# A change to a kernel

A Trainium2 kernel in Tile. Each change is traced through the code before it is run; then its result is given, and at the end why.

## The inputs

From the reference program:

~~~python
kernel_name = 'mk_perceiver_d1_seqx_r2_7116a6'
~~~

The reference program's inputs, by name, type and shape:

~~~text
x: float32 [1, 512, 512]
ctx_1024: float32 [1, 8192, 512]
L0_xattn_gamma_x: float32 [512]
L0_xattn_beta_x: float32 [512]
L0_xattn_gamma_l: float32 [512]
L0_xattn_beta_l: float32 [512]
L0_xattn_Wq: float32 [512, 512]
L0_xattn_Wkv: float32 [512, 1024]
L0_xattn_Wo: float32 [512, 512]
L0_attn_Wq: float32 [8, 512, 512]
L0_attn_bq: float32 [8, 512]
L0_attn_Wk: float32 [8, 512, 512]
L0_attn_bk: float32 [8, 512]
L0_attn_Wv: float32 [8, 512, 512]
L0_attn_bv: float32 [8, 512]
L0_attn_Wo: float32 [8, 512, 512]
L0_attn_bo: float32 [8, 512]
L0_attn_ln1_s: float32 [8, 512]
L0_attn_ln1_b: float32 [8, 512]
L0_attn_Wf1: float32 [8, 512, 2048]
L0_attn_bf1: float32 [8, 2048]
L0_attn_Wf2: float32 [8, 2048, 512]
L0_attn_bf2: float32 [8, 512]
L0_attn_ln2_s: float32 [8, 512]
L0_attn_ln2_b: float32 [8, 512]
L0_ffn_controller: float32 [512, 16, 4]
L0_ffn_f1: float32 [512, 16, 4, 64]
L0_ffn_f2: float32 [16, 4, 64, 512]
L0_ffn_bias: float32 [16, 4, 64]
~~~

## The kernel

This version passes the check below.

~~~python
from contextlib import ExitStack
import concourse.bass as bass
import concourse.tile as tile
from concourse import mybir
from concourse._compat import with_exitstack
from concourse.masks import make_identity
F32 = mybir.dt.float32
I32 = mybir.dt.int32
AF = mybir.ActivationFunctionType
ALU = mybir.AluOpType
AX = mybir.AxisListType
PSUM = bass.MemoryType.PSUM
DRAM = bass.MemoryType.DRAM
P = 128
D = 512
DC = D // P
T = 512
TT = T // P
CTX = 8192
BLK = 512
NBLK = CTX // BLK
SPT = 4
NT = NBLK // SPT
NCHUNK = (CTX + T) // P
HD = 64
NPAIR = 4
NL = 8
DFF = 2048
NF = DFF // P
GS = 16
NG = T // GS
NES = 64
SCALE = HD**-0.5
C_GX, C_BX, C_GL, C_BL = 0, 4, 8, 12
C_BQ, C_BK, C_BV = 16, 48, 80
C_BF1 = 112
C_EB = C_BF1 + NL * NF
NCOL = C_EB + NES // 2
R_BO, R_S1, R_B1, R_BF2, R_S2, R_B2 = range(6)
K_ROT, K_MASK, K_GM, K_TIE, K_PICK = 0, 128, 640, 648, 664
NSQ = NES * (P // GS) // P
NC = 664
NK = NC + NSQ * P
@with_exitstack
def perceiver_kernel(
    ctx: ExitStack, tc: tile.TileContext, x, cx, wq_x, wkv_x, wo_x, wq, wk, wv, wo, wf1, wf2,
    ctrl, f1, f2, cols, rows, consts, trig, out,
):
    nc = tc.nc
    def pool(name, bufs, space=None, stack=ctx):
        kw = {} if space is None else {"space": space}
        return stack.enter_context(tc.tile_pool(name=name, bufs=bufs, **kw))
    cpool = pool("const", 1)
    res = pool("res", 1)
    small = pool("small", 4)
    BIGW = DC * 512
    def big_tile(p, name):
        return p.tile([P, BIGW], F32, tag="big", name=name)
    ident = cpool.tile([P, P], F32, name="ident")
    make_identity(nc, ident)
    x_sb = res.tile([P, TT, D], F32, name="x_sb")
    col = cpool.tile([P, NCOL], F32, name="col")
    nc.sync.dma_start(out=col, in_=cols)
    cst = cpool.tile([P, NC], F32, name="cst")
    nc.sync.dma_start(out=cst, in_=consts[:, :NC])
    def rsqrt_of(var, n, eps):
        ve = small.tile([P, n], F32, tag=f"ve{n}", name="ve")
        nc.vector.tensor_scalar(ve, var, eps, None, ALU.add)
        yi = small.tile([P, n], I32, tag=f"yi{n}", name="yi")
        nc.vector.tensor_scalar(yi, ve.bitcast(I32), 1, None, ALU.logical_shift_right)
        vh = small.tile([P, n], F32, tag=f"vh{n}", name="vh")
        nc.vector.tensor_scalar(vh, ve, -0.5, None, ALU.mult)
        yg = small.tile([P, n], I32, tag=f"yg{n}", name="yg")
        nc.vector.tensor_scalar(yg, yi, -1.0, float(0x5F3759DF), ALU.mult, ALU.add)
        y = yg.bitcast(F32)
        for _ in range(3):
            t = small.tile([P, n], F32, tag=f"nt{n}", name="nt")
            if n == 1:
                nc.vector.scalar_tensor_tensor(t, y, y, vh, ALU.mult, ALU.mult)
            else:
                nc.vector.tensor_tensor(t, y, y, ALU.mult)
                nc.vector.tensor_tensor(t, t, vh, ALU.mult)
            y2 = small.tile([P, n], F32, tag=f"ny{n}", name="ny")
            nc.vector.scalar_tensor_tensor(y2, t, 1.5, y, ALU.add, ALU.mult)
            y = y2
        return y
    def moments(src, n):
        mv = small.tile([P, n, 2], F32, tag=f"mv{n}", name="mv")
        for i in range(n):
            st = small.tile([P, 6], F32, tag="st", name="st")
            nc.vector.bn_stats(st, src[:, i, :])
            nc.vector.bn_aggr(mv[:, i, :], st)
        return mv
    def normalize(dst, src, n, eps):
        mv = moments(src, n)
        r = rsqrt_of(mv[:, :, 1], n, eps)
        for i in range(n):
            nc.vector.tensor_scalar(
                dst[:, i, :], src[:, i, :], mv[:, i, 0:1], r[:, i : i + 1], ALU.subtract, ALU.mult
            )
    def weights(p, src, name):
        w = big_tile(p, name)[:, : DC * 512].rearrange("p (c f) -> p c f", c=DC)
        nc.sync.dma_start(out=w, in_=src.rearrange("(c p) f -> p c f", p=P))
        return w
    xa = ExitStack()
    xpool = pool("xattn", 1, stack=xa)
    cbp = pool("x_rows", 4, stack=xa)
    xnp = pool("x_feat", 4, stack=xa)
    kvp = pool("x_kv", 24, stack=xa)
    sp = pool("x_s", 17, stack=xa)
    tmp = pool("x_tmp", 1, stack=xa)
    ps_s = pool("ps_s", 3, PSUM, stack=xa)
    ps_j = pool("ps_j", 2, PSUM, stack=xa)
    ps_m = pool("ps_m", 1, PSUM, stack=xa)
    ps_o = pool("ps_o", 1, PSUM, stack=xa)
    xa.enter_context(tc.manual_schedule(engines={nc.tensor.engine}))
    def rows_tile(name):
        return cbp.tile([P, D], F32, tag="rows", name=name)
    def kv_tile(name):
        return kvp.tile([P, BLK], F32, tag="kv", name=name)
    def bank(name, shape=None):
        return ps_j.tile(shape or [P, BLK], F32, tag="j", name=name)
    def load_rows(tiles, src):
        for t, dst in enumerate(tiles):
            nc.sync.dma_start(out=dst, in_=src[t * P : (t + 1) * P, :])
    mvs, roots = {}, {}
    def moments_of(b, t):
        if t == 0:
            mvs[b] = small.tile([P, TT, 2], F32, tag="mvx", name="mvx")
        st = small.tile([P, 6], F32, tag="st", name="st")
        nc.vector.bn_stats(st, rows_of[b][t])
        nc.vector.bn_aggr(mvs[b][:, t, :], st)
    def roots_of(b):
        roots[b] = rsqrt_of(mvs[b][:, :, 1], TT, 1e-5)
    def centre(b, t):
        src = rows_of[b][t]
        nc.vector.tensor_scalar(
            src, src, mvs[b][:, t, 0:1], roots[b][:, t : t + 1], ALU.subtract, ALU.mult
        )
    def normalizing(b):
        yield from ((moments_of, b, t) for t in range(TT))
        yield (roots_of, b)
        yield from ((centre, b, t) for t in range(TT))
    lat = [rows_tile(f"lat{t}") for t in range(TT)]
    load_rows(lat, x)
    wqx = [kv_tile(f"wqx{c}") for c in range(DC)]
    load_rows(wqx, wq_x)
    wkv = xpool.tile([P, DC, 2 * D], F32, tag="wkv", name="wkv")
    nc.sync.dma_start(out=wkv, in_=wkv_x.rearrange("(c p) f -> p c f", p=P))
    ones = cpool.tile([P, HD], F32, name="ones")
    nc.gpsimd.memset(ones, 1.0)
    qT = xpool.tile([P, NPAIR, T], F32, tag="qT", name="qT")
    oT = [xpool.tile([P, 2, T], F32, tag=f"oT{p}", name=f"oT{p}") for p in range(2)]
    oT += [x_sb[:, 2 * i : 2 * i + 2, :] for i in range(2)]
    H2 = HD // 2
    k_sb, v_sb, xT, part, rows_of, trigs = {}, {}, {}, {}, {}, {}
    def transpose_rows(b, dc, gcol, bcol):
        tiles = rows_of[b]
        pt = bank("pt")
        for t in range(TT):
            nc.tensor.transpose(pt[:, t * P : (t + 1) * P], tiles[t][:, dc * P : (dc + 1) * P], ident)
        xT[b, dc] = xnp.tile([P, BLK], F32, tag="xn", name="xn")
        nc.scalar.activation(
            xT[b, dc], pt, AF.Identity,
            bias=col[:, bcol + dc : bcol + dc + 1], scale=col[:, gcol + dc : gcol + dc + 1],
        )
    def keys_of(b, j):
        pk = bank("pk")
        for dc in range(DC):
            nc.tensor.matmul(
                pk, wkv[:, dc, j * P : (j + 1) * P], xT[b, dc], start=(dc == 0), stop=(dc == DC - 1)
            )
        half = j % 2
        if half == 0:
            for c in ("cos0", "sin0", "sin1", "cos1"):
                part[c] = tmp.tile([P, BLK], F32, tag=c, name=c)
        if b == 0:
            nc.scalar.copy(part["cos" + str(half)], pk)
        else:
            for i, c in enumerate(("cos", "sin")):
                nc.vector.tensor_tensor(part[c + str(half)], pk, trigs[b][:, i, :], ALU.mult)
        if half == 0:
            return
        lo, hi = part["cos0"], part["cos1"]
        if b:
            nc.gpsimd.tensor_tensor(lo, lo, part["sin1"], ALU.subtract)
            nc.gpsimd.tensor_tensor(hi, hi, part["sin0"], ALU.add)
        for p in (j - 1, j):
            k_sb[b, p] = kv_tile(f"k{b}_{p}")
            for h in range(2):
                src = slice((p % 2 * 2 + h) * H2, (p % 2 * 2 + h + 1) * H2)
                for i, half_of in enumerate((lo, hi)):
                    o = h * HD + i * H2
                    nc.sync.dma_start(out=k_sb[b, p][o : o + H2, :], in_=half_of[src, :])
    def values_of(b, t):
        pv = bank("pv")
        for dc in range(DC):
            nc.tensor.matmul(
                pv, xT[b, dc][:, t * P : (t + 1) * P], wkv[:, dc, D:], start=(dc == 0), stop=(dc == DC - 1)
            )
        for p in range(NPAIR):
            if t == 0:
                v_sb[b, p] = kv_tile(f"v{b}_{p}")
            nc.scalar.copy(v_sb[b, p][:, t * P : (t + 1) * P], pv[:, p * P : (p + 1) * P])
    wo_last, x_last = [], []
    def fetch_block(b):
        rows_of[b] = [rows_tile(f"cb{t}") for t in range(TT)]
        load_rows(rows_of[b], cx[(b - 1) * BLK : b * BLK, :])
        trigs[b] = xpool.tile([P, 2, BLK], F32, tag="trig", name="tg", bufs=1)
        nc.sync.dma_start(out=trigs[b], in_=trig[:, b - 1])
    def normalize_block(b):
        for f, *a in normalizing(b):
            f(*a)
    def fetch_last():
        wo_last.extend(rows_tile(f"wo{p}") for p in range(NPAIR))
        load_rows(wo_last, wo_x)
    rows_of[0] = lat
    normalize_block(0)
    normalize_block(0)
    for dc in range(DC):
        transpose_rows(0, dc, C_GL, C_BL)
    fetch_block(1)
    for p in range(NPAIR):
        pk = bank("pq")
        for dc in range(DC):
            nc.tensor.matmul(
                pk, wqx[dc][:, p * P : (p + 1) * P], xT[0, dc], start=(dc == 0), stop=(dc == DC - 1)
            )
        nc.vector.tensor_scalar(qT[:, p, :], pk, SCALE, None, ALU.mult)
    for j in range(DC):
        keys_of(0, j)
        values_of(0, j)
    normalize_block(1)
    STEP = 3
    units, met, k = [], [0] * NPAIR, 0
    while min(met) < NCHUNK:
        p = k % NPAIR
        upto = min(NCHUNK, int(5 + STEP * k)) if k else 4
        if upto > met[p]:
            units.append((p, met[p], upto))
            met[p] = upto
        k += 1
    size = [c1 - c0 for p, c0, c1 in units]
    last_of = {p: max(u for u in range(len(units)) if units[u][0] == p) for p in range(NPAIR)}
    steps = [(u, i) for u, n in enumerate(size) for i in range(n)]
    end = [sum(size[: u + 1]) - 1 for u in range(len(units))]
    todo = {}
    def at(s, f, *a):
        todo.setdefault(s, []).append((f, a))
    need = {}
    for s, (u, i) in enumerate(steps):
        need.setdefault((units[u][1] + i) // TT, s)
    begin = 0
    for b in range(1, NBLK + 1):
        work = [(0.55, transpose_rows, b, dc, C_GX, C_BX) for dc in range(DC)]
        work.append((0.0, fetch_block, b + 1) if b < NBLK else (0.0, fetch_last))
        ahead = list(normalizing(b + 1)) if b < NBLK else []
        for f, j in zip((keys_of, keys_of, values_of, keys_of, keys_of, values_of, values_of, values_of),
                        (0, 1, 0, 2, 3, 1, 2, 3)):
            work.append((3.47, f, b, j))
            if len(work) > 7:
                work += [(0.0, *ahead.pop(0)) for _ in range(min(2, len(ahead)))]
        stop = max(begin + 1, need[b] - 1)
        total, done = sum(c[0] for c in work), 0.0
        for c, f, *a in work:
            at(begin + min(int(done / total * (stop - begin)), stop - begin - 1), f, *a)
            done += c
        begin = stop
    scores, mx, mrow, alpha, mbc, es, po = {}, {}, {}, {}, {}, {}, {}
    def score(u, i):
        p, c0, c1 = units[u]
        b, o = divmod((c0 + i) * P, BLK)
        pc = [ps_s.tile([P, T], F32, tag="s", name="pc") for h in range(2)]
        for h in range(2):
            hs = slice(h * HD, (h + 1) * HD)
            nc.tensor.matmul(pc[h], k_sb[b, p][hs, o : o + P], qT[hs, p, :], start=True, stop=True)
        sc = scores[u, i] = sp.tile([P, 2, T], F32, tag="s", name="sc")
        for h in range(2):
            nc.scalar.copy(sc[:, h, :], pc[h])
            if i == 1:
                if h == 0:
                    mx[u] = xpool.tile([P, 2, T], F32, tag="mx", name="mx")
                nc.vector.tensor_tensor(mx[u][:, h, :], pc[h], scores[u, 0][:, h, :], ALU.max)
            elif i:
                nc.vector.tensor_tensor(mx[u][:, h, :], pc[h], mx[u][:, h, :], ALU.max)
    def maxima(u):
        p = units[u][0]
        new = small.tile([P, 2 * TT], F32, tag="mrow", name="mrow", bufs=8)
        for h in range(2):
            pt = bank("pmx", [P, TT, P])
            for qc in range(TT):
                nc.tensor.transpose(pt[:, qc, :], mx[u][:, h, qc * P : (qc + 1) * P], ident)
            nc.vector.tensor_reduce(new[:, h * TT : (h + 1) * TT], pt, AX.X, ALU.max)
        if p in mrow:
            nc.vector.tensor_tensor(new, new, mrow[p], ALU.max)
            a = alpha[u] = small.tile([P, 2 * TT], F32, tag="alpha", name="alpha", bufs=4)
            nc.vector.tensor_tensor(a, mrow[p], new, ALU.subtract)
            nc.scalar.activation(a, a, AF.Exp)
        mrow[p] = new
    def maxima_rows(u):
        mbc[u] = ps_m.tile([P, 2, T], F32, tag="m", name="mbc")
        m = mrow[units[u][0]]
        for c in range(2 * TT):
            h, qc = divmod(c, TT)
            nc.tensor.transpose(
                mbc[u][:, h, qc * P : (qc + 1) * P], m[:, c : c + 1].to_broadcast([P, P]), ident
            )
    def shrink(u):
        p = units[u][0]
        pa = bank("pa")
        for qc in range(TT):
            for h in range(2):
                c = h * TT + qc
                nc.tensor.matmul(
                    pa[h * HD : (h + 1) * HD, qc * P : (qc + 1) * P],
                    alpha[u][:, c : c + 1].to_broadcast([P, HD]), ident,
                    start=True, stop=True,
                )
        nc.vector.tensor_tensor(
            oT[p], oT[p], pa.unsqueeze(1).to_broadcast([P, 2, T]), ALU.mult
        )
    def exponentials(u, i):
        sc = scores[u, i]
        nc.vector.tensor_tensor(sc, sc, mbc[u], ALU.subtract)
        nc.scalar.activation(sc, sc, AF.Exp)
        if i == 1:
            es[u] = xpool.tile([P, 2, T], F32, tag="es", name="es")
            nc.gpsimd.tensor_tensor(es[u], scores[u, 0], sc, ALU.add)
        elif i:
            nc.gpsimd.tensor_tensor(es[u], es[u], sc, ALU.add)
    def weigh(u, i):
        p, c0, c1 = units[u]
        b, t = divmod(c0 + i, TT)
        if i == 0:
            if u in alpha:
                shrink(u)
            po[u] = ps_o.tile([P, T], F32, tag="o", name="po")
        for h in range(2):
            nc.tensor.matmul(
                po[u][h * HD : (h + 1) * HD, :],
                v_sb[b, p][:, t * P + h * HD : t * P + (h + 1) * HD],
                scores[u, i][:, h, :], start=(i == 0), stop=(i == c1 - c0 - 1),
            )
        if i == c1 - c0 - 1:
            gather(oT[p][:, 0, :], po[u], u)
    outT = {}
    def gather(dst, src, u):
        if u in alpha:
            nc.vector.tensor_tensor(dst, src, dst, ALU.add)
        else:
            nc.scalar.copy(dst, src)
    def sums(u):
        p = units[u][0]
        pd = bank("pd")
        for h in range(2):
            nc.tensor.matmul(pd[h * HD : (h + 1) * HD, :], ones, es[u][:, h, :], start=True, stop=True)
        gather(oT[p][:, 1, :], pd, u)
        if u == last_of[p]:
            outT[p] = kv_tile(f"out{p}")
            nc.vector.reciprocal(oT[p][:, 1, :], oT[p][:, 1, :])
            nc.vector.tensor_tensor(outT[p], oT[p][:, 0, :], oT[p][:, 1, :], ALU.mult)
    for u, n in enumerate(size):
        at(end[u], maxima, u)
        span = size[u + 1] if u + 1 < len(size) else n
        for i in range(n):
            s = end[u] + 2 + i * span // n
            at(s, exponentials, u, i)
            at(s + 2, weigh, u, i)
        at(end[u] + 1 + span + 2, sums, u)
    rank = {exponentials: 3, maxima: 2, maxima_rows: 4, weigh: 5, sums: 6}
    for u in range(len(size)):
        at(end[u] + 1, maxima_rows, u)
    for s in range(max(todo) + 1):
        if s < len(steps):
            score(*steps[s])
        for f, a in sorted(todo.get(s, []), key=lambda e: rank.get(e[0], 1)):
            f(*a)
    x_last.extend(xnp.tile([P, D], F32, tag="xn", name="xl") for t in range(TT))
    load_rows(x_last, x)
    for t in range(TT):
        pc = bank("pc")
        for p in range(NPAIR):
            nc.tensor.matmul(
                pc, outT[p][:, t * P : (t + 1) * P], wo_last[p], start=(p == 0), stop=(p == NPAIR - 1)
            )
        nc.vector.tensor_tensor(x_sb[:, t, :], pc, x_last[t], ALU.add)
    xa.close()
    big = pool("big", 2 * NT)
    fc_ = pool("f_c", 1)
    w_c = fc_.tile([P, DC, NES], F32, name="w_c")
    nc.sync.dma_start(out=w_c, in_=ctrl.rearrange("(c p) e -> p c e", p=P))
    pick = fc_.tile([NES, NSQ, P], F32, name="pick")
    nc.sync.dma_start(
        out=pick, in_=consts[:NES, K_PICK : K_PICK + NSQ * P].rearrange("s (q r) -> s q r", q=NSQ)
    )
    def transpose_into(dst, src, t, space, tag):
        pt = space.tile([P, DC, P], F32, tag=tag, name="pt")
        for dc in range(DC):
            nc.tensor.transpose(pt[:, dc, :], src[:, dc * P : (dc + 1) * P], ident)
        nc.scalar.copy(dst[:, :, t * P : (t + 1) * P], pt)
    with ExitStack() as s_:
        mm = pool("ps_mm", 5, PSUM, stack=s_)
        acc = pool("ps_acc", 3, PSUM, stack=s_)
        cpl = pool("s_cur", 2, stack=s_)
        rpool = pool("s_rows", 1, stack=s_)
        qkv = pool("s_qkv", 2, stack=s_)
        fea = pool("s_fea", 4, stack=s_)
        hpool = pool("s_h", NF, stack=s_)
        H = T // 2
        EARLY = 5
        ncol = rpool.tile([P, C_BV - C_BQ], F32, name="ncol")
        nc.vector.tensor_scalar(ncol, col[:, C_BQ:C_BV], -1.0, None, ALU.mult)
        def elu1(ps, c, e, accum=None):
            m = qkv.tile([P, T], F32, name="m")
            nc.scalar.activation(m, ps, AF.Relu, bias=ncol[:, c - C_BQ : c - C_BQ + 1], scale=-1.0)
            r = qkv.tile([P, T], F32, name="r")
            nc.scalar.activation(r, ps, AF.Relu, bias=col[:, c : c + 1])
            nc.scalar.activation(m, m, AF.Exp, scale=-1.0)
            nc.vector.scalar_tensor_tensor(m, m, -1.0, r, ALU.add, ALU.add)
            if accum is None:
                nc.gpsimd.tensor_scalar(e, m, 1.0, None, ALU.add)
            else:
                nc.vector.tensor_scalar(e, m, 1.0, None, ALU.add, ALU.add, accum_out=accum)
        def feature(ps, w, c0, xT, t0=0, n=T):
            for dc in range(DC):
                nc.tensor.matmul(
                    ps[:, t0 : t0 + n], w[:, dc, c0 : c0 + P], xT[:, dc, t0 : t0 + n],
                    start=(dc == 0), stop=(dc == DC - 1),
                )
        def features(chunks, xT, late, done):
            held = [(mm.tile([P, T], F32, tag="mm", name="ps"), *c) for c in chunks[:EARLY]]
            for t0 in (0, H):
                for i, (ps, w, c0) in enumerate(held):
                    feature(ps, w, c0, xT, t0, H)
                    if t0:
                        done(i, ps)
                if not t0:
                    for t, src in late:
                        transpose_into(xT, src, t, acc, "acc")
            for i, (w, c0) in enumerate(chunks[EARLY:], EARLY):
                ps = mm.tile([P, T], F32, tag="mm", name="ps")
                feature(ps, w, c0, xT)
                done(i, ps)
        def residual(ps, old, bias, mv, i, t):
            g = qkv.tile([P, D], F32, tag="g", name="g", bufs=4)
            nc.vector.tensor_tensor(g, ps, bias, ALU.add)
            nc.scalar.activation(g, g, AF.Gelu_apprx_tanh)
            nc.vector.tensor_tensor(g, g, old[:, t, :], ALU.add)
            st = small.tile([P, 6], F32, tag="st", name="st")
            nc.vector.bn_stats(st, g)
            nc.vector.bn_aggr(mv[:, i, :], st)
            return g
        def norm(g, mv, r, i, new, scale, shift, t):
            nc.vector.scalar_tensor_tensor(g, g, mv[:, i, 0:1], scale, ALU.subtract, ALU.mult)
            nc.vector.scalar_tensor_tensor(new[:, t, :], g, r[:, i : i + 1], shift, ALU.mult, ALU.add)
        cur = cpl.tile([P, TT, D], F32, tag="cur", name="cur0")
        curT = cpl.tile([P, DC, T], F32, tag="curT", name="curT0")
        normalize(cur, x_sb, TT, 1e-5)
        late = []
        for t in range(TT):
            transpose_into(curT, cur[:, t, :], t, acc, "acc")
        s_.enter_context(tc.manual_schedule(engines={nc.tensor.engine}))
        for l in range(NL):
            w_k = weights(big, wk[l], f"wk{l}")
            w_q = weights(big, wq[l], f"wq{l}")
            w_v = weights(big, wv[l], f"wv{l}")
            w_o = weights(big, wo[l], f"wo{l}")
            w_1 = [weights(big, wf1[l][:, i * 512 : (i + 1) * 512], f"w1_{l}_{i}") for i in range(4)]
            w_2 = [weights(big, wf2[l][i * 512 : (i + 1) * 512, :], f"w2_{l}_{i}") for i in range(4)]
            row = []
            for i in range(6):
                rt = rpool.tile([P, D], F32, tag="row", name=f"row{l}_{i}", bufs=9)
                nc.scalar.dma_start(out=rt, in_=rows[l, i].partition_broadcast(P))
                row.append(rt)
            kf, ksum, y, vt = {}, {}, {}, {}
            def taken(i, ps):
                ac = i % DC
                if i < DC:
                    kf[ac] = fea.tile([P, T], F32, tag="k", name="kf")
                    ksum[ac] = small.tile([P, 1], F32, tag="ksum", name="ksum")
                    elu1(ps, C_BK + l * DC + ac, kf[ac], ksum[ac])
                elif i < 2 * DC:
                    qf = fea.tile([P, T], F32, tag="q", name="qf", bufs=2)
                    elu1(ps, C_BQ + l * DC + ac, qf)
                    y[ac] = fea.tile([P, T], F32, tag="y", name="y")
                    nc.vector.tensor_scalar(y[ac], qf, ksum[ac], 1e-6, ALU.mult, ALU.add)
                    nc.vector.reciprocal(y[ac], y[ac])
                    nc.gpsimd.tensor_tensor(y[ac], qf, y[ac], ALU.mult)
                else:
                    c = C_BV + l * DC + ac
                    kvs = small.tile([P, 1], F32, tag="kvs", name="kvs")
                    nc.vector.scalar_tensor_tensor(
                        kf[ac], ps, col[:, c : c + 1], kf[ac], ALU.add, ALU.mult, accum_out=kvs
                    )
                    nc.vector.tensor_scalar(y[ac], y[ac], kvs, None, ALU.mult)
                    vt[ac] = y[ac]
            chunks = [(w, ac * P) for w in (w_k, w_q, w_v) for ac in range(DC)]
            features(chunks, curT, late, taken)
            mid = cpl.tile([P, TT, D], F32, tag="cur", name="mid")
            midT = cpl.tile([P, DC, T], F32, tag="curT", name="midT")
            for t0 in (0, 2):
                po = [acc.tile([P, D], F32, tag="acc", name=f"po_{l}_{t0 + i}") for i in range(2)]
                cuts = (0, DC - 1, DC) if t0 == 0 else (0, DC)
                for a0, a1 in zip(cuts, cuts[1:]):
                    for i in range(2):
                        ts = slice((t0 + i) * P, (t0 + i + 1) * P)
                        for ac in range(a0, a1):
                            nc.tensor.matmul(
                                po[i], vt[ac][:, ts], w_o[:, ac, :], start=(ac == 0), stop=(ac == DC - 1)
                            )
                mv = small.tile([P, 2, 2], F32, tag="mv2", name="mv")
                g = [residual(po[i], cur, row[R_BO], mv, i, t0 + i) for i in range(2)]
                r = rsqrt_of(mv[:, :, 1], 2, 1e-6)
                for i in range(2):
                    norm(g[i], mv, r, i, mid, row[R_S1], row[R_B1], t0 + i)
            for t in range(2):
                transpose_into(midT, mid[:, t, :], t, acc, "acc")
            late = [(t, mid[:, t, :]) for t in (2, 3)]
            hT = {}
            def hidden(fc, ps):
                hT[fc] = hpool.tile([P, T], F32, tag="h", name="h")
                c = C_BF1 + l * NF + fc
                nc.scalar.activation(hT[fc], ps, AF.Gelu_apprx_tanh, bias=col[:, c : c + 1])
            features([(w_1[fc // 4], (fc % 4) * P) for fc in range(NF)], midT, late, hidden)
            cur = cpl.tile([P, TT, D], F32, tag="cur", name="cur")
            curT = cpl.tile([P, DC, T], F32, tag="curT", name="curT") if l + 1 < NL else None
            for t in range(TT):
                pf = acc.tile([P, D], F32, tag="acc", name="pf")
                for fc in range(NF):
                    nc.tensor.matmul(
                        pf, hT[fc][:, t * P : (t + 1) * P], w_2[fc // 4][:, fc % 4, :],
                        start=(fc == 0), stop=(fc == NF - 1),
                    )
                mv = small.tile([P, 1, 2], F32, tag="mv1", name="mv")
                g = residual(pf, mid, row[R_BF2], mv, 0, t)
                norm(g, mv, rsqrt_of(mv[:, :, 1], 1, 1e-6), 0, cur, row[R_S2], row[R_B2], t)
                if l + 1 < NL and t and t < 3:
                    transpose_into(curT, cur[:, t - 1, :], t - 1, acc, "acc")
            late = [(t, cur[:, t, :]) for t in (2, 3)]
        for t in range(TT):
            nc.vector.tensor_tensor(x_sb[:, t, :], x_sb[:, t, :], cur[:, t, :], ALU.add)
    with ExitStack() as f_:
        mm = pool("ps_mmf", 4, PSUM, stack=f_)
        acc = pool("ps_accf", 4, PSUM, stack=f_)
        fp = pool("f", 1, stack=f_)
        ft = pool("f_t", 3, stack=f_)
        fb = pool("f_b", 10, stack=f_)
        w_f1 = [weights(big, f1[:, i * 512 : (i + 1) * 512], f"f1_{i}") for i in range(8)]
        z = big_tile(fb, "z").rearrange("p (t d) -> p t d", t=TT)
        zT = big_tile(fb, "zT").rearrange("p (c t) -> p c t", c=DC)
        perm = fp.tile([NES, T], F32, name="perm")
        selT = [big_tile(fb, f"selT{dc}").rearrange("p (e g) -> p e g", e=NES) for dc in range(DC)]
        w_f2 = [weights(fb if i < 4 else big, f2[i * 512 : (i + 1) * 512, :], f"f2_{i}") for i in range(8)]
        GT = P // GS
        for t in range(TT):
            ts = slice(t * P, (t + 1) * P)
            normalize(z[:, t : t + 1], x_sb[:, t : t + 1], 1, 1e-5)
            transpose_into(zT, z[:, t, :], t, mm, "mm")
            pl = mm.tile([NES, P], F32, tag="mm", name="pl")
            for dc in range(DC):
                nc.tensor.matmul(pl, w_c[:, dc, :], zT[:, dc, ts], start=(dc == 0), stop=(dc == DC - 1))
            lg = ft.tile([NES, GT, GS], F32, name="lg")
            nc.vector.tensor_tensor(
                lg, pl.rearrange("p (g s) -> p g s", s=GS),
                cst[:NES, K_TIE : K_TIE + GS].unsqueeze(1).to_broadcast([NES, GT, GS]), ALU.add,
            )
            gm = ft.tile([NES, GT], F32, name="gm")
            nc.vector.tensor_reduce(gm, lg, AX.X, ALU.max)
            nc.vector.tensor_tensor(
                perm[:, ts].rearrange("p (g s) -> p g s", s=GS), lg,
                gm.unsqueeze(2).to_broadcast([NES, GT, GS]), ALU.is_equal,
            )
            pp = mm.tile([P, NES], F32, tag="mm", name="pp")
            nc.tensor.transpose(pp, perm[:, ts], ident[:NES, :NES])
            bd = ft.tile([P, NES, GT], F32, name="bd")
            nc.vector.tensor_tensor(
                bd, pp.unsqueeze(2).to_broadcast([P, NES, GT]),
                cst[:, K_GM : K_GM + GT].unsqueeze(1).to_broadcast([P, NES, GT]), ALU.mult,
            )
            for dc in range(DC):
                psl = mm.tile([P, NES, GT], F32, tag="mm", name="psl")
                nc.tensor.matmul(
                    psl.rearrange("p e g -> p (e g)"), z[:, t, dc * P : (dc + 1) * P],
                    bd.rearrange("p e g -> p (e g)"), start=True, stop=True,
                )
                eng = nc.scalar.copy if dc % 2 else nc.vector.tensor_copy
                eng(selT[dc].rearrange("p e (g t) -> p e g t", t=TT)[:, :, :, t], psl)
        px = []
        for q in range(NSQ):
            pe = mm.tile([P, T], F32, tag="mm", name="pe")
            nc.tensor.matmul(pe, pick[:, q, :], perm, start=True, stop=True)
            px.append(fp.tile([P, T], F32, name=f"px{q}"))
            nc.vector.tensor_tensor(px[q], pe, cst[:, K_MASK : K_MASK + T], ALU.mult)
        NPR = NES // 2
        PB = 512 // NG
        inn = fp.tile([P, NPR, NG], F32, name="inn")
        it2 = [big_tile(fb, f"it2_{q}").rearrange("p (t d) -> p t d", t=TT) for q in range(NSQ)]
        for bk in range(NPR // PB):
            pi = mm.tile([P, PB, NG], F32, tag="mm", name="pi")
            for k in range(PB):
                for e in range(2):
                    es = 2 * (bk * PB + k) + e
                    for dc in range(DC):
                        nc.tensor.matmul(
                            pi[e * HD : (e + 1) * HD, k, :],
                            w_f1[es // 8][:, dc, (es % 8) * HD : (es % 8 + 1) * HD],
                            selT[dc][:, es, :], start=(dc == 0), stop=(dc == DC - 1),
                        )
            dst = inn[:, bk * PB : (bk + 1) * PB, :]
            bcol = col[:, C_EB + bk * PB : C_EB + (bk + 1) * PB]
            nc.vector.tensor_tensor(dst, pi, bcol.unsqueeze(2).to_broadcast([P, PB, NG]), ALU.add)
            nc.vector.tensor_scalar(dst, dst, 0.0, None, ALU.max)
        for o in range(NES // 8):
            pis = [mm.tile([P, D], F32, tag="mm", name=f"pis{e}") for e in range(2)]
            for k in range(4):
                for e in range(2):
                    hs = slice(e * HD, (e + 1) * HD)
                    nc.tensor.matmul(
                        pis[e][k * NG : (k + 1) * NG, :], inn[hs, 4 * o + k, :], w_f2[o][hs, k, :],
                        start=True, stop=True,
                    )
            for e in range(2):
                it = ft.tile([P, D], F32, name="it", bufs=6)
                (nc.scalar.copy if e else nc.vector.tensor_copy)(it, pis[e])
                j = 2 * (o % 2) + e
                for t in range(TT):
                    (nc.sync if e else nc.gpsimd).dma_start(
                        out=it2[o // 2][j * NG : (j + 1) * NG, t, :],
                        in_=it.rearrange("(r t) d -> t r d", t=TT)[t],
                    )
        po = [acc.tile([P, D], F32, tag="acc", name=f"po_f{t}") for t in range(TT)]
        for q in range(NSQ):
            for t in range(TT):
                nc.tensor.matmul(
                    po[t], px[q][:, t * P : (t + 1) * P], it2[q][:, t, :], start=(q == 0), stop=(q == NSQ - 1)
                )
        for t in range(TT):
            y = ft.tile([P, D], F32, name="y")
            nc.vector.tensor_tensor(y, po[t], x_sb[:, t, :], ALU.add)
            nc.sync.dma_start(out=out[t * P : (t + 1) * P, :], in_=y)
def _constants():
    import numpy as np
    f = np.float32
    c = np.zeros((P, NK), f)
    for m in range(P):
        lo = m % HD < HD // 2
        c[m + HD // 2 if lo else m - HD // 2, K_ROT + m] = -1.0 if lo else 1.0
    rows = np.arange(P)
    c[:, K_MASK : K_MASK + T] = np.arange(T)[None, :] // GS % (P // GS) == rows[:, None] % (P // GS)
    c[:, K_GM : K_GM + P // GS] = np.arange(P // GS)[None, :] == rows[:, None] // GS
    c[:, K_TIE : K_TIE + GS] = np.linspace(0.0, 1e-6, GS).astype(f)
    j, k = rows // NG, rows % NG // (P // GS)
    for q in range(NSQ):
        c[8 * (2 * q + j // 2) + j % 2 + 2 * k, K_PICK + q * P + rows] = 1.0
    inv = (f(1.0) / np.power(f(10000.0), np.arange(0, HD, 2, dtype=f) / f(HD))).astype(f)
    theta = np.arange(CTX, dtype=f)[None, :] * inv[rows % (HD // 2)][:, None]
    trig = np.stack([np.cos(theta), np.sin(theta)], 1).astype(f)
    trig = trig.reshape(P, 2, NBLK, BLK).transpose(0, 2, 1, 3)
    return c, np.ascontiguousarray(trig)
def kernel(**inputs):
    import numpy as np
    import concourse.bacc as bacc
    from concourse.bass_utils import run_bass_kernel_spmd
    a = {k: np.asarray(v) for k, v in inputs.items()}
    xa, at, ff = ({k[len(s):]: v for k, v in a.items() if k.startswith(s)} for s in ("L0_xattn_", "L0_attn_", "L0_ffn_"))
    def by_feature(v):
        return v.reshape(-1, P).T
    cols = np.concatenate(
        [by_feature(v) for v in (
            xa["gamma_x"], xa["beta_x"], xa["gamma_l"], xa["beta_l"],
            at["bq"], at["bk"], at["bv"], at["bf1"], ff["bias"],
        )], axis=1,
    )
    rows = np.stack([at[k] for k in ("bo", "ln1_s", "ln1_b", "bf2", "ln2_s", "ln2_b")], axis=1)
    consts, trig = _constants()
    halves = np.arange(D).reshape(2, 4, 2, HD // 2).transpose(0, 2, 1, 3).reshape(D)
    halves = np.concatenate([halves, D + np.arange(D)])
    send = {
        "x": a["x"].reshape(T, D), "cx": a["ctx_1024"].reshape(CTX, D),
        "wq_x": xa["Wq"], "wkv_x": xa["Wkv"][:, halves], "wo_x": xa["Wo"],
        "wq": at["Wq"], "wk": at["Wk"], "wv": at["Wv"], "wo": at["Wo"], "wf1": at["Wf1"], "wf2": at["Wf2"],
        "ctrl": ff["controller"].reshape(D, NES), "f1": ff["f1"].reshape(D, NES * HD),
        "f2": ff["f2"].reshape(NES * HD, D),
        "cols": cols, "rows": rows, "consts": consts, "trig": trig,
    }
    nc = bacc.Bacc("TRN2", target_bir_lowering=False, num_devices=1)
    arrays, args = {}, []
    for name, v in send.items():
        v = np.ascontiguousarray(v)
        arrays[f"in_{name}"] = v
        args.append(
            nc.dram_tensor(f"in_{name}", v.shape, mybir.dt.from_np(v.dtype), kind="ExternalInput").ap()
        )
    out = nc.dram_tensor("out_0", (T, D), F32, kind="ExternalOutput")
    args.append(out.ap())
    with tile.TileContext(nc) as tc:
        perceiver_kernel(tc, *args)
    r = run_bass_kernel_spmd(nc, [arrays], core_ids=[0])
    return r.results[0]["out_0"].reshape(1, T, D)
~~~

## The check

Each version is built for the chip and then run in the instruction-level simulator with its race detector on. The run must end, and the outputs must be finite and agree with the reference within bounds. A version can fail by a data race, a semaphore race, a deadlock, NaN or inf, wrong values, a read of memory that it has not written, or a refusal by the build. The simulator fills memory that was never written with NaN and refuses most reads of bytes that still belong to an earlier tile. Tile gives a tile its slot at its first write; tiles of one tag take their slots in the order in which the code first writes them, while other ready work may be reordered; a deadlock over slots is found when the kernel is built. The race detector takes semaphore waits and drains, with what follows from them, as order. Queue order serves between TensorE's matmuls and transposes, except in the row-tile case below; on another engine it does not order a compute instruction's write after an earlier compute instruction's read, whatever the distance. It also counts as data races, when nothing orders them, two engines on one PSUM bank and 32-partition quadrant, reads included; two matmuls from different row tiles of one tiling mode into one bank and quadrant; and two Pool instructions in which different Q7 cores both read or both write the same 16 partitions, the cores being counted from each operand's start partition. A wait on an engine's compute instruction covers its earlier compute instructions. Most reads of SBUF or PSUM bytes last written under another tensor's name are refused, padding included.

## Change 1, to the kernel above

~~~diff
--- before.py
+++ after.py
@@ -107,7 +107,7 @@
     cbp = pool("x_rows", 4, stack=xa)
     xnp = pool("x_feat", 4, stack=xa)
     kvp = pool("x_kv", 24, stack=xa)
-    sp = pool("x_s", 17, stack=xa)
+    sp = pool("x_s", 18, stack=xa)
     tmp = pool("x_tmp", 1, stack=xa)
     ps_s = pool("ps_s", 3, PSUM, stack=xa)
     ps_j = pool("ps_j", 2, PSUM, stack=xa)
@@ -231,11 +231,11 @@
         keys_of(0, j)
         values_of(0, j)
     normalize_block(1)
-    STEP = 3
+    STEP = 3.5
     units, met, k = [], [0] * NPAIR, 0
     while min(met) < NCHUNK:
         p = k % NPAIR
-        upto = min(NCHUNK, int(5 + STEP * k)) if k else 4
+        upto = min(NCHUNK, int(2 + STEP * k)) if k else 4
         if upto > met[p]:
             units.append((p, met[p], upto))
             met[p] = upto
~~~

### Trace

1. The hunks.
   - `sp = pool("x_s", 18, ...)`: one more [P, 2, 512] F32 slot (4096 B) for tag "s".
   - `STEP = 3.5` with `int(2 + STEP * k)`: moves the borders in `units`, and with them `size`, `end`, `need`, and the steps at which `keys_of`, `values_of`, `weigh` and `sums` are issued. Affected tags include "s", "kv" (24 slots) and "j" (2 PSUM banks).

2. Space, in bytes.
   - const 4512, res 8192, small about 3584.
   - xattn: wkv 16384, qT 8192, oT 8192, trig, mx and es 12288.
   - rows 8192, xn 8192, kv 49152, s 73728, tmp 8192.
   - The sum is about 208800. The Trainium skill's SBUF page leaves about 208 KiB (212992), so it fits. PSUM is unchanged: 3 + 2 + 2 + 1 = 8 banks.

3. Units.
   - Upper ends are 4, 5, 9, 12, 16, 19, 23, 26, 30, 33, 37, ..., 65, 68, 68, 68, 68.
   - Sizes are 4, 5, 9, 12, 12, then 14 for units 5 to 19, then 10, 7, 3. The total is 272 = 4*68, so every chunk is covered once. No unit has size 1, so `es[u]` and `mx[u]` always exist.

4. Do 18 "s" slots suffice?
   - `weigh` of item i falls n + 3 + floor(i*span/n) - i steps after its score.
   - For 14/14 that is 17; for 12→14 at i=11 it is 16; for 9→12 at i=8 it is 14. The maximum of 17 is below 18, so this tag closes.

5. Is each block projected before use?
   - `need[b]` is 8, 17, 38, 53, 67, 82, 96, 111 for b = 1..8.
   - Work for b ends by `stop = need[b] - 1`, so b=8 is spread over 95..110. No key is read before it is written.

6. Does tag "kv" keep up? Each block takes 8 tiles, from block 1 on in first-write order K0 K1, V0..V3, K2 K3. A K tile lives to the last score of its block and pair, a V tile to the last `weigh`.
   - Block 5: K2 and K3 at step 59 need 24 earlier releases, and 24 exist (v30 at 57, k22 at 58). Exact.
   - Block 6: the V tiles at step 70 need 30, and 29 exist. The 30th is k33, released by score 73. One "j" bank stays held until then, and the other serves `keys_of(6, 2)` and `sums(5)` at 72. If slots come from the free pool, this survives.
   - Block 7: the V tiles at 85 need 38, and 35 exist. The rest arrive at 87, 90 and 91. `values_of(7, 1)` at 90 holds the second bank, but score 91 needs no "j" bank and frees k50. It survives.

7. Block 8, by `begin + int(done / total * 15)`: `values_of(8, 0)` at 99, `(8, 1)` at 104, `(8, 2)` at 106.
   - V3 of block 8 is "kv" tile 64 + 2 + 4 = 70, so it needs 46 releases.
   - Released K tiles by score 106: pair 0 blocks 0-6 (7), pair 1 to chunk 27 (7), pair 2 to chunk 22 (5), pair 3 to chunk 25 (6), giving 25.
   - Released V tiles: pair 0 blocks 0-4 (5, v40 at 104), pair 1 (4), pair 2 (5), pair 3 (6), giving 20.
   - The total is 45, one short. The next release is v50, chunk 23 of unit 8 with i=7: exponentials at 97 + 2 + 7 = 106, `weigh` at 108. k71 comes at 110.

8. What happens on TensorE?
   - `nc.scalar.copy(v_sb[b, p][...], pv[...])` for p=3 of t=0 cannot run, since `v_sb[8, 3]` has no slot. The first `pv` therefore keeps its bank.
   - The `pv` of t=1 also has a p=3 copy into that same tile, so it keeps the second bank.
   - At 106, `values_of(8, 2)` calls `bank("pv")`, and both "j" slots are held.
   - `tc.manual_schedule(engines={nc.tensor.engine})` keeps TensorE in code order, so `weigh(8, 7)` at 108 stands behind this matmul. The cycle is matmul → bank → copy → kv slot → weigh → matmul. Reordering on ScalarE cannot open it.

9. Is the count consistent with the passing version?
   - There, `values_of(8, 2)` falls at 112 (block 8 over 96..118). By then 27 K and 23 V tiles are released, 50 against 46. Block 6 there meets its demand exactly (30 at 73). The count agrees.

10. Other places.
   - `sums` stays behind the last `weigh`, and `mrow` and `alpha` keep their order per pair.
   - The extra "s" slot does nothing for "kv". No race or wrong operand was found.

11. Weighing: space and "s" slots close, while the kv/bank cycle at step 106 holds on every schedule that respects the TensorE order. The forecast is a slot deadlock found at build.

Verdict before the run: it deadlocks (chance of passing: 6 in 100).

### Result

The version deadlocked.

~~~text
DeadlockException: Deadlock detected!
Tile cb0_3646 (needed by I-3650, InstDMACopy from kernel.py::125) is waiting for a slot of tag 'rows' of pool 'x_rows' (bufs=4); all of that tag's slots are held by cb0_3217, cb1_3218, cb2_3219, cb3_3220.
Tile tg_3654 (needed by I-3655, InstDMACopy from kernel.py::210) is waiting for a slot of tag 'trig' of pool 'xattn' (bufs=1); all of that tag's slots are held by tg_3225.
Tile pv_3529 (needed by I-3530, InstMatmult from kernel.py::198) is waiting for a slot of tag 'j' of pool 'ps_j' (bufs=2); all of that tag's slots are held by pv_3324, pv_3490.
Tile v8_3_3335 (needed by I-3336, InstTensorCopy from kernel.py::204) is waiting for a slot of tag 'kv' of pool 'x_kv' (bufs=24); all of that tag's slots are held by k5_2_2158, k6_2_2598, k6_3_2603, k7_0_2846, k7_1_2851, k7_2_3013, k7_3_3018, k8_0_3261, k8_1_3266, v4_1_1628, v5_0_2065, v5_1_2067, v5_2_2069, v6_0_2475, v6_1_2477, v6_2_2479, v6_3_2481, v7_0_2914, v7_1_2916, v7_2_2918, v7_3_2920, v8_0_3329, v8_1_3331, v8_2_3333.
If the tiles on a line above must be live at the same time, raise bufs= for their tag or give some of them another tag.
  line 696, in kernel: with tile.TileContext(nc) as tc:
~~~

## Trying a fix

Steps 7 and 8 found this cycle: `v8_3` waits for "kv", whose 24 slots are held; the "pv" tiles of `values_of(8, 0)` and `(8, 1)` hold both "j" banks, and the third waits. The 46th release comes only at step 108. One further "kv" slot makes 45 suffice.

~~~diff
--- before.py
+++ after.py
@@ -107,5 +107,5 @@
     cbp = pool("x_rows", 4, stack=xa)
     xnp = pool("x_feat", 4, stack=xa)
-    kvp = pool("x_kv", 24, stack=xa)
+    kvp = pool("x_kv", 25, stack=xa)
     sp = pool("x_s", 18, stack=xa)
     tmp = pool("x_tmp", 1, stack=xa)
~~~

With 25 slots `v8_3` needs 45 releases, present after score 106, before `values_of(8, 2)`. The hidden block 9 case closes likewise: `v9_3` needs 53, reached by score 120, just before `values_of(9, 2)`; blocks 15 and 16 repeat this at 218 and 232. These fits are exact, the main risk. Space becomes 208800 + 2048 = 210848 bytes, below the limit of about 208 KiB. Chance of passing: 84 in 100.

The patched version passed the check.

The run confirms that 25 "kv" slots suffice with the changed borders and 18 "s" slots, in the check and not on a chip. It shows no single release step, so the exact fits at 106, 120, 218 and 232 rest on the recount. The numbers 45, 46 and 53 above leave out the four `wqx` tiles, which take "kv" slots first and are released early; with them they are 49, 50 and 57, and needs and releases grow alike. The patch cures the fault, adds no order and keeps the whole change, giving up 2048 bytes. The same line serves block 9; the code shows no other place to mend.

## Why change 1 failed

The deciding rule comes from the message and the code: a tile waits until a slot of its tag is free, and here the releasing instruction is queued behind the waiter, in the code order that TensorE keeps. Before the change the borders put `values_of(8, 2)` at step 112, when 54 releases met a need of 50, the four `wqx` tiles counted; that slack, not the 24 slots alone, protected these lines.

On a chip. The build stops while the instructions are being ordered, so no program exists and nothing reaches a chip.

The trace in hindsight. The forecast was right, and by the real cause. Recounted, the s-slot lag of 17, the counts for blocks 5, 6 and 7 (24, 29, 35) and the passing version's 50 and 30 all hold, with the four `wqx` tiles left out of needs and releases alike.

Two slips change nothing. Step 7 calls V3 of block 8 "kv" tile 70, but the four `wqx` tiles come first through `kv_tile`: it is tile 74 and needs 50 releases, of which 49 exist, still one short. Step 5 says "spread over 95..110", but the cap `stop - begin - 1` allows 109 at most, and the last work falls at 108. Step 9's "96..118" likewise has 117 as its highest allowed step.

The failing run settles the doubt in step 6: the earlier blocks got through, since block 8's tiles are the ones stuck. The trace counts no block after 8. The patched version passes, so with 25 slots none of the blocks 9 to 16 deadlocks.

To carry over. When a change moves the unit borders of a hand-ordered TensorE schedule, count for each block the slot releases issued before the matmul that asks for a further PSUM bank of the shared tag while waiting copies hold every one. Compare that count with the tile's ordinal minus `bufs`, counting every tile of the tag on both sides; one missing release is enough to deadlock.
